# A change to a kernel

A Trainium2 kernel in Tile for eight cores. Each change is traced through the code before it is run; then its result is given, and at the end why.

## The inputs

From the reference program:

~~~python
kernel_name = 'mk_hybrid_d1_jaxref_r4_bd9baf'
~~~

The reference program's inputs, by name, type and shape, before any split over the cores:

~~~text
L0_attn_a_inputs_q: bfloat16 [4, 2048, 256]
L0_attn_a_Wq: bfloat16 [256, 256]
L0_attn_a_bq: bfloat16 [256]
L0_attn_a_Wk: bfloat16 [256, 256]
L0_attn_a_bk: bfloat16 [256]
L0_attn_a_Wv: bfloat16 [256, 256]
L0_attn_a_bv: bfloat16 [256]
L0_attn_a_Wo: bfloat16 [256, 256]
L0_attn_a_bo: bfloat16 [256]
L0_attn_b_qw: bfloat16 [256, 256]
L0_attn_b_qb: bfloat16 [256]
L0_attn_b_kw: bfloat16 [256, 256]
L0_attn_b_vw: bfloat16 [256, 256]
L0_attn_b_vb: bfloat16 [256]
L0_attn_b_ow: bfloat16 [256, 256]
L0_attn_b_ob: bfloat16 [256]
L0_attn_b_lna_w: bfloat16 [256]
L0_attn_b_lnb_w: bfloat16 [256]
L0_attn_b_lnc_w: bfloat16 [16]
L0_attn_b_lnd_w: bfloat16 [16]
L0_attn_b_lqw: bfloat16 [16, 16]
L0_attn_b_lqb: bfloat16 [16]
L0_attn_b_lkw: bfloat16 [16, 16]
L0_attn_b_lkb: bfloat16 [16]
L0_attn_b_lvw: bfloat16 [16, 16]
L0_attn_b_lvb: bfloat16 [16]
L0_ffn_Ws1: bfloat16 [256, 128]
L0_ffn_Ws2: bfloat16 [128, 256]
L0_ffn_W1: bfloat16 [8, 256, 128]
L0_ffn_W2: bfloat16 [8, 128, 256]
L0_ffn_Wr: bfloat16 [256, 8]
~~~

## The kernel

This version passes the check below. Parts that the changes do not touch are left out, as marked.

~~~python
import numpy as np
from concourse import mybir, bass
from concourse.libnrt import PhysicalAddress, get_dma_mask_from_physical, logical_to_physical_core_id
from concourse.kernels.custom_comms.operand import DstId, remote_transfer
BF = mybir.dt.bfloat16
F32 = mybir.dt.float32
AF = mybir.ActivationFunctionType
OP = mybir.AluOpType
AX = mybir.AxisListType
ET = mybir.EngineType
LN_EPS = 1e-5
P = "L0_attn_a_"
Q = "L0_attn_b_"
R = "L0_ffn_"
def input_shard_spec():
    return {}
def consts():
    c = np.zeros((128, 816), np.float32)
    c[:, 0:128] = np.eye(128)
    for p in range(128):
        h = p // 16
        c[p, 128 + 16 * h:128 + 16 * h + 16] = 1.0
# ... lines 23 to 34 left out
def route(arm, dst_rank):
    me = arm.logical % 8
    lg = arm.logical - me + dst_rank
    ps = arm.pa.phys
    pd = logical_to_physical_core_id(lg, arm.node_id_4, trn_type="TRN2") if arm.node_id_4 is not None else None
    pa = PhysicalAddress.from_phys(pd)
    mask = get_dma_mask_from_physical(ps, pd)
    return DstId(rid=arm.pa.rid, pnc=pa.pnc), mask
LOGIT_MAX = 7.0
DIFF_SUM = 22000.0
EARLY = 2
BNS = ((0, 0), (0, 1), (2, 1), (3, 1), (4, 1))
DIRECT = ((0, 0), (0, 1))
HACT = ()
POOLQ = ()
def kernel(tc, ins, outs):
# ... lines 51 to 56 left out
    with tc.sbuf_pool(name="w", bufs=1) as wp, tc.sbuf_pool(name="wk", bufs=4) as wk, \
            tc.sbuf_pool(name="sp", bufs=1) as sp, tc.psum_pool(name="ps", bufs=1) as ps:
        def W(shape, name, dt=BF):
            return wp.tile(shape, dt, name=name)
        def S(shape, name, dt=F32):
            return sp.tile(shape, dt, name=name)
        sa = ps.tile([128, 512], F32, name="sa")
# ... lines 64 to 86 left out
        def wsrc(n):
            return ins[n][:, :].rearrange("(a p) o -> p a o", p=128)
        def row(n):
            return ins[n][:].rearrange("(a o) -> a o", a=1)
        def colv(n):
            return ins[n][:].rearrange("(p o) -> p o", o=1)
# ... lines 93 to 157 left out
        PIECES = [(0, 0, 1), (1, 0, 2), (2, 0, 2), (3, 0, 2), (0, 1, 1)]
        WID = [n * 256 for k, (c, t0, n) in enumerate(PIECES)]
# ... lines 160 to 180 left out
        def run(gens):
            live = [[s, g] for s, g in gens]
            tick = 0
            while live:
                for e in list(live):
                    if e[0] <= tick:
                        try:
                            next(e[1])
                        except StopIteration:
                            live.remove(e)
                tick += 1
        def aggr_rstd(st, n, tag):
            mv = wk.tile([128, 2, 2], F32, name="mv" + tag, tag="mv" + tag)
            rs = wk.tile([128, 2], F32, name="rs" + tag, tag="rs" + tag)
            nm = wk.tile([128, 2], F32, name="nm" + tag, tag="nm" + tag)
            for t in range(n):
                ve.bn_aggr(out=mv[:, t, :], in_=st[:, t, :])
            sc.activation(rs[:, 0:n], mv[:, 0:n, 1], AF.Ln, bias=epsc[:])
            sc.activation(rs[:, 0:n], rs[:, 0:n], AF.Exp, scale=-0.5)
            ve.scalar_tensor_tensor(out=nm[:, 0:n], in0=mv[:, 0:n, 0], scalar=-1.0, in1=rs[:, 0:n], op0=OP.mult, op1=OP.mult)
            return mv, rs, nm
# ... lines 202 to 212 left out
        def gen_early(pool):
            U = [sa[:, 0:256], sa[:, 256:512]]
# ... lines 215 to 220 left out
            wc = pool.tile([128, 2, 136], F32, name="wc", tag="kv", bufs=4)
# ... lines 222 to 227 left out
        def gen_prep(pool):
            gp.tensor_copy(out=lwr[:], in_=lw[:].unsqueeze(2).broadcast_to([16, 3, 8, 16]))
            for i, rhs in enumerate((Ct, Ct, It)):
                pe.matmul(sa[:, 16 * i:16 * i + 16], lhsT=lwr[:, i, :, :].rearrange("p a b -> p (a b)"), rhs=rhs[:, 0:16], start=True, stop=True, skip_group_check=True)
            pe.matmul(sa[:, 48:50], lhsT=It, rhs=lncr[:], start=True, stop=True, skip_group_check=True)
            yield
            for i in range(3):
                ve.tensor_tensor(out=Mw[:, i, :].rearrange("p (a b) -> p a b", a=8), in0=sa[:, 16 * i:16 * i + 16].unsqueeze(1).broadcast_to([128, 8, 16]),
                                 in1=mask3, op=OP.mult)
            ve.tensor_copy(out=lcd1[:], in_=sa[:, 48:49])
            ve.scalar_tensor_tensor(out=lcds[:], in0=sa[:, 49:50], scalar=0.25, in1=lcd1[:], op0=OP.mult, op1=OP.mult)
            yield
            for i, w in enumerate((qw, kw, vw)):
                for ih in range(2):
                    for oh in range(2):
                        pe.matmul(sa[:, ih * 256 + oh * 128:ih * 256 + oh * 128 + 128], lhsT=w[:, oh, ih * 128:ih * 128 + 128], rhs=Mw[:, i, :],
                                  start=True, stop=True, skip_group_check=True)
                yield
                sc.copy(w2[i][:].rearrange("p a b -> p (a b)"), sa[:])
                yield
            for i, rhs in enumerate((Ct, Ct, It)):
                for h in range(2):
                    gg = sa[:, 2 * i + h:2 * i + h + 1]
                    pe.matmul(gg, lhsT=rhs, rhs=lb[:, i:i + 1], start=True, stop=i == 1, skip_group_check=True)
                    if i != 1:
                        pe.matmul(gg, lhsT=Mw[:, i, :], rhs=cols[:, 2 if i == 0 else 3, h:h + 1], start=False, stop=True, skip_group_check=True)
            yield
            ve.tensor_copy(out=bcol[:].rearrange("p a b -> p (a b)"), in_=sa[:, 0:6])
            yield
            tp = pool.tile([128, 2, 256], BF, name="tp", tag="tp", offset=0)
            for oh in range(2):
                for jh in range(2):
                    pe.transpose(tp[:, jh, oh * 128:oh * 128 + 128], ow[:, oh, jh * 128:jh * 128 + 128], ident)
            yield
            ve.tensor_copy(out=owT[:], in_=tp[:])
            ve.tensor_scalar(out=bce[:], in0=bcol[:, 2, :], scalar1=evf[:], scalar2=None, op0=OP.mult)
            yield
            for jh in range(2):
                for a in range(2):
                    pe.matmul(sa[:, jh * 137:jh * 137 + 137], lhsT=ow[:, a, jh * 128:jh * 128 + 128], rhs=wsc[:, a, :], start=a == 0, stop=a == 1, skip_group_check=True)
            yield
            sc.copy(ows[:].rearrange("p a b -> p (a b)"), sa[:, 0:274])
            yield
        with tc.collective(replica_groups=[list(range(8))], shared_outs=[theirs[:], flr[:]] + [r[:] for r in rbuf], sems=7) as tcc:
            with tc.psum_pool(name="pa", bufs=1) as pa:
                warm = pa.tile([128, 512], F32, name="warm", tag="kv", bufs=4)
                for i in range(17):
                    pe.matmul(warm[:], lhsT=zz[:, 0:128], rhs=zz[:], start=True, stop=True)
                kvacc = pa.tile([128, 2, 129], F32, name="kvacc")
                lastmm = [None]
                kvmm = [None] * 4
                def genA(c):
                    st = wk.tile([128, 2, 6], F32, name="sta", tag="sta")
# ... lines 281 to 285 left out
                    xn = wk.tile([128, 2, 256], BF, name="xn", tag="xn")
# ... lines 287 to 292 left out
                    tp = pa.tile([128, 2, 256], BF, name="tp", tag="tp", bufs=2)
# ... lines 294 to 299 left out
                    kp, vp = (pa.tile([128, 2, 256], F32, name=nm_, tag="kv", bufs=4) for nm_ in ("kp", "vp"))
# ... lines 301 to 307 left out
                    e = wk.tile([128, 2, 256], BF, name="e", tag="e")
# ... lines 309 to 311 left out
                    kf = wk.tile([128, 2, 256], BF, name="kf", tag="kf")
# ... lines 313 to 320 left out
                def genQ(c):
                    qp = pa.tile([128, 2, 256], F32, name="qp", tag="kv", bufs=4)
                    for h in range(2):
                        for i in range(2):
                            pe.matmul(qp[:, h, :], lhsT=wq[:, i, h * 128:h * 128 + 128], rhs=xnT[:, c, i, :], start=i == 0, stop=False, skip_group_check=True)
                        pe.matmul(qp[:, h, :], lhsT=bq[:, h * 128:h * 128 + 128], rhs=ones[:, 0:256], start=False, stop=True, skip_group_check=True)
                    yield
                    e = wk.tile([128, 2, 256], BF, name="eq", tag="eq", bufs=2)
                    sc.activation(e[:], qp[:], AF.Exp, bias=neg1[:])
                    yield
                    ve.scalar_tensor_tensor(out=qf[:, :, c * 256:c * 256 + 256], in0=e[:], scalar=1.0, in1=qp[:], op0=OP.min, op1=OP.max)
                    yield
# ... lines 333 to 347 left out
            with tc.psum_pool(name="pb", bufs=1, reuse_waits="tile") as pb:
                def MM(shape, name, dt=F32):
                    return pb.tile(shape, dt, name=name, tag="mm", bufs=2, offset=5 * 2048)
# ... lines 351 to 354 left out
                def gen_state():
                    ve.tensor_tensor(out=kvs[:], in0=mine[:], in1=theirs[:], op=OP.add)
                    ksc = S([128, 2], "ksc")
                    ve.tensor_copy(out=ksc[:], in_=kvs[:, :, 136])
                    f = ksE[:].rearrange("p a b -> p (a b)")
                    ve.tensor_copy(out=bass.AP(f.tensor, f.offset, [list(f.ap[0]), [136 * 2, 4], [136, 2], [1, 8]]),
                                   in_=kvs[:, :, 128:136].unsqueeze(1).broadcast_to([128, 4, 2, 8]))
                    for k in range(2):
                        nr = MM([128, 128], "nr")
                        for b in range(4 * k, 4 * k + 4):
                            for h in range(2):
                                nrmm[0] = pe.matmul(nr[:], lhsT=ksE[:, 2 * (b % 4) + h, :], rhs=qf[:, h, b * 128:b * 128 + 128], start=(b % 4 == 0 and h == 0), stop=(b % 4 == 3 and h == 1))
                        if k == 0:
                            wps = MM([128, 2, 256], "wps")
                            for h in range(2):
                                pe.matmul(wps[:, h, :], lhsT=kvs[:, h, 0:128], rhs=wo[:, h, :], start=True, stop=True, skip_group_check=True)
                        yield
                        rcl = wk.tile([64, 128], F32, name="rcl", tag="rcl")
                        sc.activation(rcl[:], nr[0:64, :], AF.Ln)
                        sc.activation(rcl[:], rcl[:], AF.Exp, scale=-1.0)
                        if k == 0:
                            for h in range(2):
                                ve.scalar_tensor_tensor(out=wp2[:, h, :], in0=bvo[:, h, :], scalar=ksc[:, h:h + 1], in1=wps[:, h, :], op0=OP.mult, op1=OP.add)
                        ve.tensor_scalar(out=rc[k][0:64, :], in0=rcl[:], scalar1=1e6, scalar2=None, op0=OP.min)
                        yield
                def gen_attn(k):
                    c, t0, n = PIECES[k]
                    r = pb.tile([128, 2, 256], F32, name="xr", tag="xr", bufs=2, offset=2048)
# ... lines 383 to 391 left out
                    qh = wk.tile([128, 2, 256], BF, name="qh", tag="qh")
                    o = c * 256 + t0 * 128
                    if k in POOLQ:
                        rbs = wk.tile([128, 2, 256], BF, name="rbs", tag="rbs", bufs=2)
# ... lines 396 to 405 left out
                    xb = wk.tile([128, 2, 256], BF, name="xb", tag="xb")
# ... lines 407 to 410 left out
                def gen_ffn(k, f, xb, dst):
                    c, t0, n = PIECES[k]
                    i0 = (2 * k + f) * 2 if k < 4 else 2 * f + 1
                    tp = pb.tile([128, 2, 256], BF, name="tp", tag="tp", offset=0)
# ... lines 415 to 418 left out
                    if f == 0 and k:
                        add = wk.tile([128, 2, 256], BF, name="xbo", tag="xbo")
                        ve.tensor_tensor(out=add[:, 0:n, :], in0=xb[:, 0:n, :], in1=obb[:].unsqueeze(1).broadcast_to([128, n, 256]), op=OP.add)
                    yield
                    xT = wk.tile([128, 2, 256], BF, name="xT", tag="xT")
                    sc.copy(xT[:, :, 0:n * 128], tp[:, :, 0:n * 128])
                    bns = (k, f) in BNS
                    if bns:
                        st = wk.tile([128, 2, 6], F32, name="stf", tag="stf")
                        for t in range(n):
                            ve.bn_stats(out=st[:, t, :], in_=xb[:, t, :])
                    else:
                        xq = wk.tile([128, 2, 256], BF, name="xq", tag="xq")
# ... lines 432 to 440 left out
                    mv = wk.tile([128, 2, 2], F32, name="mvf", tag="mvf")
# ... lines 442 to 447 left out
                    rl = wk.tile([128, 256], BF, name="rl", tag="rl")
# ... lines 449 to 453 left out
                    hh = wk.tile([128, 256], BF, name="hh", tag="hh")
# ... lines 455 to 460 left out
                    y = pb.tile([128, 2, 256], F32, name="y", tag="y", bufs=2, offset=3 * 2048)
# ... lines 462 to 471 left out
                    if (k, f) not in DIRECT:
                        ys = wk.tile([128, 2, 256], BF, name="ys", tag="ys", bufs=2)
# ... lines 474 to 485 left out
                def gen_special():
# ... lines 487 to 497 left out
                    ve.tensor_scalar(out=y[:], in0=r[:], scalar1=mv[:, 0:1], scalar2=rs2[:], op0=OP.subtract, op1=OP.mult)
                    yield
                    for h in range(2):
                        pe.matmul(sa[:, 224 + 16 * h:240 + 16 * h], lhsT=y[:, h * 128:h * 128 + 128], rhs=ident[:, 0:16], start=True, stop=True, skip_group_check=True)
                    yT = [S([128, 2, 16], f"yT{j}", BF) for j in range(2)]
                    for j in range(2):
                        ve.tensor_tensor(out=yT[j][:], in0=sa[:, 224:256].rearrange("p (a b) -> p a b", a=2), in1=cols[:, j, :].unsqueeze(2).broadcast_to([128, 2, 16]), op=OP.mult)
                    yield
                    yrep = S([128, 2, 8, 16], "yrep", BF)
                    gp.tensor_copy(out=yrep[:], in_=yT[1][:].unsqueeze(2).broadcast_to([128, 2, 8, 16]))
                    qk = sa[:, 0:64].rearrange("p (a b c) -> p a b c", a=2, b=2)
                    for j in range(2):
                        for o in range(2):
                            for i in range(2):
                                pe.matmul(qk[:, j, o, :], lhsT=w2[j][:, i, o * 128:o * 128 + 128], rhs=yT[j][:, i, :], start=i == 0, stop=i == 1, skip_group_check=True)
                    qks = S([128, 2, 2, 16], "qks")
                    ve.tensor_tensor(out=qks[:], in0=qk, in1=bcol[:, 0:2, :].unsqueeze(3).broadcast_to([128, 2, 2, 16]), op=OP.add)
                    yield
                    def headrstd(src, n, tag):
                        sq = S([128, n], "sq" + tag, BF)
                        ve.tensor_tensor(out=sq[:], in0=src, in1=src, op=OP.mult)
                        ss = sa[:, 64:64 + n]
                        pe.matmul(ss, lhsT=mask16, rhs=sq[:], start=True, stop=True, skip_group_check=True)
                        rr = S([128, n], "rr" + tag)
                        sc.activation(rr[:], ss, AF.Ln, scale=1.0 / 16, bias=epsc[:])
                        sc.activation(rr[:], rr[:], AF.Exp, scale=-0.5)
                        return rr
                    rqk = headrstd(qks[:].rearrange("p a b c -> p (a b c)"), 64, "0")
                    yield
                    vr = sa[:, 256:512]
                    for i in range(2):
                        pe.matmul(vr, lhsT=yrep[:, i, :, :].rearrange("p a b -> p (a b)"), rhs=w2[2][:, i, :], start=i == 0, stop=i == 1, skip_group_check=True)
                    qp = qks[:, 0, :, :]
                    kn = S([128, 2, 16], "kn", BF)
                    ve.scalar_tensor_tensor(out=kn[:], in0=rqk[:, 32:64].rearrange("p (a b) -> p a b", a=2), scalar=lcds[:], in1=qks[:, 1, :, :], op0=OP.mult, op1=OP.mult)
                    rq, q1 = rqk[:, 0:32], qp
                    VBD = S([128, 2, 128], "VBD", BF)
                    it0 = None
                    for it in range(2):
                        if it == 1:
                            ml = sa[:, 128:160]
                            pe.matmul(ml, lhsT=Mw[:, 0, :], rhs=it0[:].rearrange("p a b -> p (a b)"), start=True, stop=True, skip_group_check=True)
                            q1t = S([128, 2, 16], "q1")
                            q1 = q1t[:]
                            ve.tensor_tensor(out=q1, in0=ml.rearrange("p (a b) -> p a b", a=2), in1=qp, op=OP.add)
                            yield
                            rq = headrstd(q1t[:].rearrange("p a b -> p (a b)"), 32, "1")[:]
                            yield
                        qn = S([128, 2, 16], f"qn{it}", BF)
                        ve.tensor_tensor(out=qn[:], in0=rq.rearrange("p (a b) -> p a b", a=2), in1=q1, op=OP.mult)
                        QBD = S([128, 2, 8, 16], f"QBD{it}", BF)
                        ve.tensor_tensor(out=QBD[:], in0=qn[:].unsqueeze(2).broadcast_to([128, 2, 8, 16]), in1=mask3.unsqueeze(1).broadcast_to([128, 2, 8, 16]), op=OP.mult)
                        yield
                        lg = sa[:, 160:192].rearrange("p (a b) -> p a b", a=2)
                        for h in range(2):
                            pe.matmul(lg[:, h, :], lhsT=QBD[:, h, :, :].rearrange("p a b -> p (a b)"), rhs=kn[:, h, :], start=True, stop=True, skip_group_check=True)
                        nmx = S([128, 2], f"nmx{it}")
                        ve.tensor_reduce(out=nmx[:], in_=lg, axis=AX.X, op=OP.max, negate=True)
                        yield
                        ee = S([128, 2, 16], f"ee{it}", BF)
                        sm = S([128, 2], f"sm{it}")
                        for h in range(2):
                            sc.activation(ee[:, h, :], lg[:, h, :], AF.Exp, bias=nmx[:, h:h + 1], accum_out=sm[:, h:h + 1])
                        if it == 0:
                            tpx = pb.tile([128, 2, 256], BF, name="tp", tag="tp", offset=0)
                            for h in range(2):
                                pe.transpose(tpx[:, h, 0:128], x1o[:, h * 128:h * 128 + 128], ident)
                            sc.copy(xTs[:], tpx[:, :, 0:128])
                        if it == 0:
                            ve.tensor_tensor(out=VBD[:], in0=vr.rearrange("p (a b) -> p a b", a=2), in1=mask16.unsqueeze(1).broadcast_to([128, 2, 128]), op=OP.mult)
                        yield
                        ve.reciprocal(out=sm[:], in_=sm[:])
                        pr = S([128, 2, 16], f"pr{it}", BF)
                        ve.tensor_tensor(out=pr[:], in0=ee[:], in1=sm[:].unsqueeze(2).broadcast_to([128, 2, 16]), op=OP.mult)
                        PBD = S([128, 2, 8, 16], f"PBD{it}", BF)
                        ve.tensor_tensor(out=PBD[:], in0=pr[:].unsqueeze(2).broadcast_to([128, 2, 8, 16]), in1=mask3.unsqueeze(1).broadcast_to([128, 2, 8, 16]), op=OP.mult)
                        yield
                        for h in range(2):
                            pe.matmul(sa[:, 224 + 16 * h:240 + 16 * h], lhsT=PBD[:, h, :, :].rearrange("p a b -> p (a b)"), rhs=R16, start=True, stop=True, skip_group_check=True)
                        if it == 1:
                            zs[0] = MM([128, 276], "z")
                            for h in range(2):
                                pe.matmul(zs[0][:, 0:128], lhsT=wsc[:, h, 0:128], rhs=xTs[:, h, :], start=h == 0, stop=False, skip_group_check=True)
                        pT = S([128, 2, 16], f"pT{it}", BF)
                        ve.tensor_copy(out=pT[:], in_=sa[:, 224:256].rearrange("p (a b) -> p a b", a=2))
                        yield
                        o = sa[:, 192:224].rearrange("p (a b) -> p a b", a=2)
                        for h in range(2):
                            pe.matmul(o[:, h, :], lhsT=VBD[:, h, :], rhs=pT[:, h, :], start=True, stop=True, skip_group_check=True)
                        if it == 1:
                            ve.scalar_tensor_tensor(out=itz[:, :, 0:16], in0=o, scalar=evf[:], in1=bce[:].unsqueeze(2).broadcast_to([128, 2, 16]), op0=OP.mult, op1=OP.add)
                        itn = S([128, 2, 16], f"it{it}", BF)
                        ve.tensor_tensor(out=itn[:], in0=o, in1=bcol[:, 2, :].unsqueeze(2).broadcast_to([128, 2, 16]), op=OP.add)
                        if it == 0:
                            it0 = itn
                        yield
                    dd = S([128, 2, 16], "dd")
                    ve.tensor_tensor(out=dd[:], in0=itn[:], in1=it0[:], op=OP.subtract)
                    ve.tensor_reduce(out=dsum[:], in_=dd[:].rearrange("p a b -> p (a b)"), axis=AX.X, op=OP.add, apply_absolute_value=True)
                    ddb = S([128, 1], "ddb", BF)
                    ve.tensor_tensor(out=ddb[:], in0=dsum[:], in1=evf[:], op=OP.mult)
                    sp_ddb[0] = ddb
                    yield
                def gen_tail():
                    i0 = 2
                    z, xT, x2s = zs[0], xTs, x1o
                    xo = sa[0:16, 256:512]
                    for h in range(2):
                        pe.matmul(z[:, 0:16], lhsT=ows[:, h, 0:128], rhs=itz[:, h, 0:16], start=False, stop=h == 1, skip_group_check=True)
                    for h in range(2):
                        pe.matmul(xo, lhsT=itz[:, h, 0:16], rhs=owT[:, h, :], start=h == 0, stop=h == 1, skip_group_check=True)
                    rl = wk.tile([128, 256], BF, name="rl", tag="rl")
                    sc.activation(rl[:, 0:128], z[:, 0:128], AF.Relu)
                    ve.tensor_tensor(out=x2s[0:16, :], in0=xo, in1=x2s[0:16, :], op=OP.add)
                    st = S([128, 6], "st_t")
                    ve.bn_stats(out=st[:], in_=x2s[:])
                    hh = wk.tile([128, 256], BF, name="hh", tag="hh")
                    ve.tensor_tensor(out=hh[:, 0:128], in0=rl[:, 0:128], in1=rl[:, 0:128], op=OP.mult)
                    mv = S([128, 2], "mv_t")
                    ve.bn_aggr(out=mv[:], in_=st[:])
                    ve.tensor_scalar(out=mv[:, 1:2], in0=mv[:, 1:2], scalar1=LN_EPS, scalar2=None, op0=OP.add)
                    ve.reciprocal(out=r2[:, i0:i0 + 1], in_=mv[:, 1:2])
                    y = sa[:, 0:256]
                    pe.matmul(y, lhsT=hh[:, 0:128], rhs=ws2[:], start=True, stop=True, skip_group_check=True)
                    yield
                    ve.scalar_tensor_tensor(out=fin[0][:], in0=y, scalar=r2[:, i0:i0 + 1], in1=x2s[:], op0=OP.mult, op1=OP.add)
                    yield
                    lgm = z[:, 256:265]
                    for h in range(2):
                        pe.matmul(lgm, lhsT=xT[:, h, :], rhs=wsc[:, h, 128:137], start=h == 0, stop=False, skip_group_check=True)
                    for h in range(2):
                        pe.matmul(lgm[0:16, :], lhsT=itz[:, h, 0:16], rhs=ows[:, h, 128:137], start=False, stop=h == 1, skip_group_check=True)
                    ve.tensor_reduce(out=amx[:, i0:i0 + 1], in_=lgm[:, 0:8], axis=AX.X, op=OP.max, apply_absolute_value=True)
                    pe.matmul(sa[:, 256:257], lhsT=ones[:, 0:128], rhs=sp_ddb[0][:], start=True, stop=True, skip_group_check=True)
                    ve.tensor_scalar(out=dfl[:], in0=sa[:, 256:257], scalar1=DIFF_SUM / 4, scalar2=None, op0=OP.is_ge)
                    yield
                ov = out.rearrange("(r i p) d -> p r i d", r=8, i=8)
                ov2 = out.rearrange("(r c p t) d -> c p r (t d)", r=8, c=4, t=2)
                def send(k):
                    c, t0, n = PIECES[k]
                    for arm in tc.SwitchCoreId([ET.Pool, ET.SP], n=256):
                        me = arm.logical % 8
                        if me:
                            d, mask = route(arm, 0)
                            tcc.remote_dma_fused([remote_transfer(dst_ids=[d], dma_engine_mask=mask, remote_sem=tcc.sems[k].sem,
                                                                  src=fin[k][:], dst=rbuf[k][:, me, :])])
                        else:
                            m = sum(bin(get_dma_mask_from_physical(logical_to_physical_core_id(arm.logical + s, arm.node_id_4, trn_type="TRN2"), arm.pa.phys)).count("1") for s in range(1, 8))
                            tcc.wait_inc(tcc.sems[k], m, acquire=[rbuf[k][:]])
                            fk = fin[k][:, 0:n * 256].rearrange("p (t d) -> p t d", d=256)
                            if n == 2:
                                sy.dma_start(out=ov2[c, :, 0, :], in_=fin[k][:])
                                sy.dma_start(out=ov2[c, :, 1:8, :], in_=rbuf[k][:, 1:8, :])
                            else:
                                i = t0
                                sy.dma_start(out=ov[:, 0, i, :], in_=fk[:, 0, :])
                                sy.dma_start(out=ov[:, 1:8, i, :], in_=rbuf[k][:, 1:8, 0:256])
                def send_flags():
                    mx = S([128, 1], "mx")
                    am2 = S([128, 16], "am2")
                    ve.tensor_tensor(out=am2[:], in0=amx[:], in1=amx[:], op=OP.mult)
                    ve.tensor_tensor(out=am2[:], in0=am2[:], in1=r2[:], op=OP.mult)
                    ve.tensor_reduce(out=mx[:], in_=am2[:], axis=AX.X, op=OP.max)
                    ve.scalar_tensor_tensor(out=fls[:, 0:1], in0=mx[:], scalar=LOGIT_MAX * LOGIT_MAX, in1=dfl[:], op0=OP.is_ge, op1=OP.max)
                    for arm in tc.SwitchCoreId([ET.Pool], n=256):
                        me = arm.logical % 8
                        if me:
                            d, mask = route(arm, 0)
                            tcc.remote_dma_fused([remote_transfer(dst_ids=[d], dma_engine_mask=mask, remote_sem=tcc.sems[6].sem, src=fls[:], dst=flr[:, me, :])])
                        else:
                            m = sum(bin(get_dma_mask_from_physical(logical_to_physical_core_id(arm.logical + s, arm.node_id_4, trn_type="TRN2"), arm.pa.phys)).count("1") for s in range(1, 8))
                            tcc.wait_inc(tcc.sems[6], m, acquire=[flr[:]])
                            gp.tensor_copy(out=flg[:, 0:1], in_=fls[:, 0:1])
                            gp.tensor_copy(out=flg[:, 1:8], in_=flr[:, 1:8, 0])
                def gen_chunk(k):
                    n = PIECES[k][2]
                    x2[k] = wk.tile([128, 2, 256], BF, name="x2", tag="x2", bufs=5)
                    yield from gen_attn(k)
                    if k == 0:
                        yield from gen_ffn(k, 0, xbs[k], x1s[:].unsqueeze(1))
                        g = gen_special()
                        while True:
                            with tc.high_priority():
                                if next(g, 1):
                                    break
                            yield
                    else:
                        yield from gen_ffn(k, 0, xbs[k], x2[k])
                    if k == 0:
                        yield from gen_tail()
                        return
                    yield from gen_ffn(k, 1, x2[k], fin[k][:].rearrange("p (t d) -> p t d", d=256))
                def late(g):
                    while nrmm[0] is None:
                        yield
                    while True:
                        with tc.issue_after(nrmm[0].ins):
                            if next(g, 1):
                                return
                        yield
                for g in (gen_state(), late(gen_prep(pb)), gen_chunk(0), gen_chunk(1), gen_chunk(2), gen_chunk(3), gen_chunk(4)):
                    for _ in g:
                        pass
                for k in (1, 2, 3, 4, 0):
                    send(k)
                send_flags()
        pe.matmul(sa[0:1, 0:8], lhsT=ones[:, 0:1], rhs=flg[:], start=True, stop=True, skip_group_check=True)
        ve.tensor_reduce(out=flgi[:], in_=sa[0:1, 0:8], axis=AX.X, op=OP.max)
        need = nc.values_load(flgi[:], min_val=0, max_val=128, skip_runtime_bounds_check_because="a count of at most 128 partitions")
        with tc.If(need > 0, preferred_fallthrough_block=False):
            exact(tc, ins, x, out, locals())
def exact(tc, ins, x, out, g):
    nc = tc.nc
    ve, sc, pe, gp = nc.vector, nc.scalar, nc.tensor, nc.gpsimd
    wkv, wq, wo, ws1, ws2, wr, bkv, bq, bo2, ob2, sel, ones, zz = (g[n] for n in "wkv wq wo ws1 ws2 wr bkv bq bo2 ob2 sel ones zz".split())
    epsc, neg1, e2, ident, mask16, mask3, m9, R16 = (g[n] for n in "epsc neg1 e2 ident mask16 mask3 m9 R16".split())
    w2, bcol, cols, Mw, lcds, owT = (g[n] for n in "w2 bcol cols Mw lcds owT".split())
    xd = nc.dram_tensor("exact_x", [8192, 256], F32)
    itd = nc.dram_tensor("exact_it", [3 * 512, 32], F32)
    xd, itd = xd[:, :], itd[:, :]
    with tc.sbuf_pool(name="fb", bufs=1) as fb, tc.psum_pool(name="fbp", bufs=1) as fp:
        def S(shape, name, dt=F32):
            return fb.tile(shape, dt, name="f_" + name)
        def mmt(shape, name, dt=F32):
            return fp.tile(shape, dt, name="f_" + name)
        w1e = S([128, 8, 2, 128], "w1e", BF)
        w2e = S([128, 8, 256], "w2e", BF)
        gp.dma_start(out=w1e[:].rearrange("p e a o -> p (e a) o"), in_=ins[R + "W1"][:, :, :].rearrange("e (a p) o -> p (e a) o", p=128))
        gp.dma_start(out=w2e[:], in_=ins[R + "W2"][:, :, :].rearrange("e p o -> p e o"))
        xf = S([128, 256], "xf")
        st, mv, rs = S([128, 6], "st"), S([128, 2], "mv"), S([128, 1], "rs")
        xn, xT = S([128, 256], "xn", BF), S([128, 2, 128], "xT", BF)
        tp, big, acc = mmt([128, 2, 128], "tp", BF), mmt([128, 512], "big"), mmt([128, 256], "acc")
        u, v = S([128, 512], "u", BF), S([128, 512], "v", BF)
        def transp(src):
            for h in range(2):
                pe.transpose(tp[:, h, :], src[:, h * 128:h * 128 + 128], ident)
            ve.tensor_copy(out=xT[:], in_=tp[:])
        def ln():
            ve.bn_stats(out=st[:], in_=xf[:])
            ve.bn_aggr(out=mv[:], in_=st[:])
            sc.activation(rs[:], mv[:, 1:2], AF.Ln, bias=epsc[:])
            sc.activation(rs[:], rs[:], AF.Exp, scale=-0.5)
            ve.tensor_scalar(out=xn[:], in0=xf[:], scalar1=mv[:, 0:1], scalar2=rs[:], op0=OP.subtract, op1=OP.mult)
            transp(xn)
        def phi(dst, src):
            sc.activation(u[:, 0:256], src, AF.Exp, bias=neg1[:])
            ve.scalar_tensor_tensor(out=dst, in0=u[:, 0:256], scalar=1.0, in1=src, op0=OP.min, op1=OP.max)
        kva, kvb = S([128, 2, 136], "kva"), S([128, 2, 136], "kvb", BF)
        kf, qf, o = S([128, 256], "kf", BF), S([128, 256], "qf", BF), S([128, 256], "o", BF)
        rn = S([128, 16], "rn")
        with tc.For_i(0, 8192, 2048) as b0:
            ve.memset(kva[:], 0.0)
            with tc.For_i(0, 2048, 128) as t:
                gp.dma_start(out=xf[:], in_=x[bass.ds(b0 + t, 128), :])
                ln()
                for h in range(2):
                    pe.matmul(big[:], lhsT=xT[:, h, :], rhs=wkv[:, h, :], start=h == 0, stop=False)
                pe.matmul(big[:], lhsT=sel[:], rhs=bkv[:], start=False, stop=True)
                phi(kf[:], big[:, 0:256])
                ve.tensor_copy(out=v[:, 0:256], in_=big[:, 256:512])
                kvp = big[:, 0:272].rearrange("p (h c) -> p h c", h=2)
                for h in range(2):
                    hs = slice(h * 128, h * 128 + 128)
                    pe.matmul(kvp[:, h, 0:128], lhsT=kf[:, hs], rhs=v[:, hs], start=True, stop=True, skip_group_check=True)
                    pe.matmul(kvp[:, h, 128:136], lhsT=kf[:, hs], rhs=ones[:, 0:8], start=True, stop=True, skip_group_check=True)
                ve.tensor_tensor(out=kva[:], in0=kva[:], in1=kvp, op=OP.add)
            ve.tensor_tensor(out=kvb[:, :, 0:128], in0=kva[:, :, 0:128], in1=mask16.unsqueeze(1).broadcast_to([128, 2, 128]), op=OP.mult)
            ve.tensor_tensor(out=kvb[:, :, 128:136], in0=kva[:, :, 128:136], in1=m9[:, 0:8].unsqueeze(1).broadcast_to([128, 2, 8]), op=OP.mult)
            with tc.For_i(0, 2048, 128) as t:
                gp.dma_start(out=xf[:], in_=x[bass.ds(b0 + t, 128), :])
                ln()
                for h in range(2):
                    for i in range(2):
                        pe.matmul(big[:, h * 128:h * 128 + 128], lhsT=wq[:, i, h * 128:h * 128 + 128], rhs=xT[:, i, :], start=i == 0, stop=False, skip_group_check=True)
                    pe.matmul(big[:, h * 128:h * 128 + 128], lhsT=bq[:, h * 128:h * 128 + 128], rhs=ones[:, 0:128], start=False, stop=True, skip_group_check=True)
                phi(qf[:], big[:, 0:256])
                for h in range(2):
                    hs = slice(h * 128, h * 128 + 128)
                    pe.matmul(big[:, hs], lhsT=qf[:, hs], rhs=kvb[:, h, 0:128], start=True, stop=True, skip_group_check=True)
                    pe.matmul(big[:, 256 + 8 * h:264 + 8 * h], lhsT=qf[:, hs], rhs=kvb[:, h, 128:136], start=True, stop=True, skip_group_check=True)
                ve.tensor_scalar(out=rn[:], in0=big[:, 256:272], scalar1=1e-6, scalar2=None, op0=OP.max)
                ve.reciprocal(out=rn[:], in_=rn[:])
                ve.tensor_tensor(out=o[:].rearrange("p (a b) -> p a b", a=16), in0=big[:, 0:256].rearrange("p (a b) -> p a b", a=16),
                                 in1=rn[:].unsqueeze(2).broadcast_to([128, 16, 16]), op=OP.mult)
                transp(o)
                for h in range(2):
                    pe.matmul(acc[:], lhsT=xT[:, h, :], rhs=wo[:, h, :], start=h == 0, stop=False)
                pe.matmul(acc[:], lhsT=sel[:], rhs=bo2[:, 0:256], start=False, stop=True)
                ve.tensor_tensor(out=xf[:], in0=xf[:], in1=acc[:], op=OP.add)
                gp.dma_start(out=xd[bass.ds(b0 + t, 128), :], in_=xf[:])
        lgt, top, gate, s1 = S([128, 8], "lgt"), S([128, 8], "top"), S([128, 8], "gate"), S([128, 1], "s1")
        def ffn():
            ln()
            for h in range(2):
                pe.matmul(big[:, 0:8], lhsT=xT[:, h, :], rhs=wr[:, h, :], start=h == 0, stop=h == 1)
            ve.tensor_copy(out=lgt[:], in_=big[:, 0:8])
            ve.max(out=top[:], in_=lgt[:])
            ve.tensor_tensor(out=s1[:], in0=top[:, 1:2], in1=top[:, 0:1], op=OP.subtract)
            sc.activation(s1[:], s1[:], AF.Exp)
            ve.tensor_scalar(out=s1[:], in0=s1[:], scalar1=1.0, scalar2=None, op0=OP.add)
            ve.tensor_scalar(out=s1[:], in0=s1[:], scalar1=1.0, scalar2=None, op0=OP.is_le)
            ve.tensor_scalar(out=gate[:], in0=lgt[:], scalar1=top[:, 0:1], scalar2=s1[:], op0=OP.is_ge, op1=OP.mult)
            for e in range(9):
                for h in range(2):
                    pe.matmul(big[:, 0:128], lhsT=ws1[:, h, :] if e == 8 else w1e[:, e, h, :], rhs=xT[:, h, :], start=h == 0, stop=h == 1)
                sc.activation(u[:, 0:128], big[:, 0:128], AF.Relu)
                ve.tensor_tensor(out=v[:, 0:128], in0=u[:, 0:128], in1=u[:, 0:128], op=OP.mult)
                pe.matmul(acc[:], lhsT=v[:, 0:128], rhs=ws2[:] if e == 8 else w2e[:, e, :], start=True, stop=True)
                ve.scalar_tensor_tensor(out=xf[:], in0=acc[:], scalar=1.0 if e == 8 else gate[:, e:e + 1], in1=xf[:], op0=OP.mult, op1=OP.add)
        its = S([128, 3, 32], "its")
        dacc = S([128, 1], "dacc")
        qks, sqb, rr = S([128, 64], "qks"), S([128, 64], "sqb", BF), S([128, 64], "rr")
        y, yT = S([128, 256], "y", BF), S([128, 2, 2, 16], "yT", BF)
        yrep, kn, qn = S([128, 2, 8, 16], "yrep", BF), S([128, 2, 16], "kn", BF), S([128, 2, 16], "qn", BF)
        BD, VBD, q1 = S([128, 2, 8, 16], "BD", BF), S([128, 2, 128], "VBD", BF), S([128, 32], "q1")
        nmx, sm, ee, pT, psb, dif = S([128, 2], "nmx"), S([128, 2], "sm"), S([128, 32], "ee"), S([128, 32], "pT", BF), S([128, 32], "psb", BF), S([128, 32], "dif")
        def v2(ap):
            return ap.rearrange("p (a b) -> p a b", a=2)
        def headrstd(src, n):
            ve.tensor_tensor(out=sqb[:, 0:n], in0=src, in1=src, op=OP.mult)
            pe.matmul(acc[:, 0:n], lhsT=mask16, rhs=sqb[:, 0:n], start=True, stop=True)
            sc.activation(rr[:, 0:n], acc[:, 0:n], AF.Ln, scale=1.0 / 16, bias=epsc[:])
            sc.activation(rr[:, 0:n], rr[:, 0:n], AF.Exp, scale=-0.5)
        def blockdiag(src):
            ve.tensor_tensor(out=BD[:], in0=v2(src).unsqueeze(2).broadcast_to([128, 2, 8, 16]), in1=mask3.unsqueeze(1).broadcast_to([128, 2, 8, 16]), op=OP.mult)
        onef = S([128, 128], "onef")
        ve.memset(onef[:], 1.0 / 2097152)
        lim, brk = S([128, 1], "lim"), S([128, 1], "brk")
        itz = S([128, 2, 128], "itz", BF)
        ve.memset(itz[:], 0.0)
        itn, obm = S([128, 32], "itn"), S([128, 256], "obm")
        ve.memset(obm[:], 0.0)
        with tc.For_i(0, 2):
            with tc.For_i(0, 8192, 128) as t:
                gp.dma_start(out=xf[:], in_=xd[bass.ds(t, 128), :])
                ve.tensor_tensor(out=xf[:], in0=xf[:], in1=obm[:], op=OP.add)
                ffn()
                ve.tensor_copy(out=o[:], in_=xf[:])
                gp.dma_start(out=xd[bass.ds(t, 128), :], in_=xf[:])
                gp.dma_start(out=out[bass.ds(t, 128), :], in_=o[:])
            ve.memset(dacc[:], 0.0)
            pe.matmul(acc[:], lhsT=sel[:], rhs=ob2[:], start=True, stop=True)
            ve.tensor_copy(out=obm[:], in_=acc[:])
            with tc.For_i(0, 4) as b:
                gp.dma_start(out=xf[:], in_=xd[bass.ds(b * 2048, 128), :])
                ve.bn_stats(out=st[:], in_=xf[:])
                ve.bn_aggr(out=mv[:], in_=st[:])
                sc.activation(rs[:], mv[:, 1:2], AF.Ln, scale=1.0 + LN_EPS, bias=e2[:])
                sc.activation(rs[:], rs[:], AF.Exp, scale=-0.5)
                ve.tensor_scalar(out=y[:], in0=xf[:], scalar1=mv[:, 0:1], scalar2=rs[:], op0=OP.subtract, op1=OP.mult)
                transp(y)
                for j in range(2):
                    ve.tensor_tensor(out=yT[:, j, :, :], in0=xT[:, :, 0:16], in1=cols[:, j, :].unsqueeze(2).broadcast_to([128, 2, 16]), op=OP.mult)
                ve.tensor_copy(out=yrep[:], in_=yT[:, 1, :, :].unsqueeze(2).broadcast_to([128, 2, 8, 16]))
                for j in range(2):
                    for h in range(2):
                        for i in range(2):
                            pe.matmul(big[:, 32 * j + 16 * h:32 * j + 16 * h + 16], lhsT=w2[j][:, i, h * 128:h * 128 + 128], rhs=yT[:, j, i, :], start=i == 0, stop=i == 1, skip_group_check=True)
                ve.tensor_tensor(out=qks[:].rearrange("p (a b) -> p a b", a=4), in0=big[:, 0:64].rearrange("p (a b) -> p a b", a=4),
                                 in1=bcol[:, 0:2, :].rearrange("p a b -> p (a b)").unsqueeze(2).broadcast_to([128, 4, 16]), op=OP.add)
                headrstd(qks[:], 64)
                ve.scalar_tensor_tensor(out=kn[:], in0=v2(rr[:, 32:64]), scalar=lcds[:], in1=v2(qks[:, 32:64]), op0=OP.mult, op1=OP.mult)
                for i in range(2):
                    pe.matmul(acc[:], lhsT=yrep[:, i, :, :].rearrange("p a b -> p (a b)"), rhs=w2[2][:, i, :], start=i == 0, stop=i == 1)
                ve.tensor_tensor(out=VBD[:], in0=v2(acc[:]), in1=mask16.unsqueeze(1).broadcast_to([128, 2, 128]), op=OP.mult)
                ve.tensor_copy(out=q1[:], in_=qks[:, 0:32])
                ve.memset(itn[:], 0.0)
                with tc.For_i(0, 3) as it:
                    ve.tensor_copy(out=psb[:], in_=itn[:])
                    pe.matmul(acc[:, 0:32], lhsT=Mw[:, 0, :], rhs=psb[:], start=True, stop=True)
                    ve.tensor_tensor(out=q1[:], in0=acc[:, 0:32], in1=q1[:], op=OP.add)
                    headrstd(q1[:], 32)
                    ve.tensor_tensor(out=qn[:], in0=v2(rr[:, 0:32]), in1=v2(q1[:]), op=OP.mult)
                    blockdiag(qn[:].rearrange("p a b -> p (a b)"))
                    for h in range(2):
                        pe.matmul(big[:, 16 * h:16 * h + 16], lhsT=BD[:, h, :, :].rearrange("p a b -> p (a b)"), rhs=kn[:, h, :], start=True, stop=True, skip_group_check=True)
                    ve.tensor_reduce(out=nmx[:], in_=v2(big[:, 0:32]), axis=AX.X, op=OP.max, negate=True)
                    for h in range(2):
                        sc.activation(ee[:, 16 * h:16 * h + 16], big[:, 16 * h:16 * h + 16], AF.Exp, bias=nmx[:, h:h + 1], accum_out=sm[:, h:h + 1])
                    ve.reciprocal(out=sm[:], in_=sm[:])
                    ve.tensor_tensor(out=v2(psb[:]), in0=v2(ee[:]), in1=sm[:].unsqueeze(2).broadcast_to([128, 2, 16]), op=OP.mult)
                    blockdiag(psb[:])
                    for h in range(2):
                        pe.matmul(big[:, 16 * h:16 * h + 16], lhsT=BD[:, h, :, :].rearrange("p a b -> p (a b)"), rhs=R16, start=True, stop=True, skip_group_check=True)
                    ve.tensor_copy(out=pT[:], in_=big[:, 0:32])
                    for h in range(2):
                        pe.matmul(big[:, 16 * h:16 * h + 16], lhsT=VBD[:, h, :], rhs=pT[:, 16 * h:16 * h + 16], start=True, stop=True, skip_group_check=True)
                    ve.tensor_tensor(out=v2(itn[:]), in0=v2(big[:, 0:32]), in1=bcol[:, 2, :].unsqueeze(2).broadcast_to([128, 2, 16]), op=OP.add)
                    gp.dma_start(out=itd[bass.ds(it * 512 + b * 128, 128), :], in_=itn[:])
                for i in range(2):
                    gp.dma_start(out=its[:, i, :], in_=itd[bass.ds(b * 128 + i * 512, 128), :])
                ve.tensor_tensor(out=dif[:], in0=its[:, 1, :], in1=its[:, 0, :], op=OP.subtract)
                ve.tensor_reduce(out=s1[:], in_=dif[:], axis=AX.X, op=OP.add, apply_absolute_value=True)
                ve.tensor_tensor(out=dacc[:], in0=dacc[:], in1=s1[:], op=OP.add)
            pe.matmul(acc[:, 0:1], lhsT=onef[:], rhs=dacc[:], start=True, stop=True)
            ve.tensor_scalar(out=lim[:], in0=acc[:, 0:1], scalar1=0.1, scalar2=0.01, op0=OP.mult, op1=OP.add)
            ve.tensor_tensor(out=brk[:], in0=acc[:, 0:1], in1=lim[:], op=OP.is_lt)
            with tc.For_i(0, 4) as b:
                for i in range(1, 3):
                    gp.dma_start(out=its[:, i, :], in_=itd[bass.ds(b * 128 + i * 512, 128), :])
# ... lines 899 to 906 left out
~~~

## The check

Each version is built for the chip and then run in the instruction-level simulator with its race detector on. The run must end, and the outputs must be finite and agree with the reference within bounds. A version can fail by a data race, a semaphore race, a deadlock, NaN or inf, wrong values, a read of memory that it has not written, or a refusal by the build. The simulator fills memory that was never written with NaN and refuses most reads of bytes that still belong to an earlier tile. Tile gives a tile its slot at its first write; tiles of one tag take their slots in the order in which the code first writes them, while other ready work may be reordered; a deadlock over slots is found when the kernel is built.

## Change 1, to the kernel above

~~~diff
--- before.py
+++ after.py
@@ -695,7 +695,7 @@
                             if next(g, 1):
                                 return
                         yield
-                for g in (gen_state(), late(gen_prep(pb)), gen_chunk(0), gen_chunk(1), gen_chunk(2), gen_chunk(3), gen_chunk(4)):
+                for g in (gen_state(), gen_chunk(1), late(gen_prep(pb)), gen_chunk(0), gen_chunk(2), gen_chunk(3), gen_chunk(4)):
                     for _ in g:
                         pass
                 for k in (1, 2, 3, 4, 0):
~~~

### Trace

1. The diff has one hunk, in the tuple of generators. `gen_chunk(1)` moves from fourth place to second, so the order becomes state, chunk 1, prep, chunk 0, chunks 2, 3, 4. No shape, index, semaphore or engine is altered. What changes is trace order on the PSUM tags `tp` (offset 0), `xr` (offset 2048, 2 bufs), `y` (offset 3*2048, 2 bufs) and `mm` (offset 5*2048, 2 bufs), on the `wk` tags, and relative to the use of `sa`.

2. How are the generators run? `for _ in g: pass` exhausts each before the next starts, so there is no interleaving: chunk 1 is traced completely, then prep, then chunk 0. Python state must therefore exist by then. `late` spins on `while nrmm[0] is None`, and `nrmm[0]` is set inside `gen_state`, still first, so that loop ends at once.

3. Does chunk 1 read anything that prep writes? `gen_prep` is printed whole. It writes `lwr`, `Mw`, `lcd1`, `lcds`, `w2`, `bcol`, `owT`, `bce`, `ows`, `sa` and a `tp` tile. The printed readers of these values are `gen_special` (`Mw`, `lcds`, `w2`, `bcol`, `bce`), `gen_tail` (`ows`, `owT`) and `exact`. All stay after prep, because chunk 0 still follows it. The printed lines of `gen_ffn` read `xb`, `obb` and the tiles of the call. Closed for printed lines; parts of `gen_attn` and `gen_ffn` are left out.

4. Does chunk 1 read anything from chunk 0? Its call is `gen_ffn(k, 0, xbs[k], x2[k])` with k=1, then `gen_ffn(k, 1, x2[k], fin[k]...)`. `x2[1]` is created in `gen_chunk(1)` itself. The special results `zs[0]`, `xTs`, `x1o`, `itz` and `sp_ddb[0]` are printed as read only in special and tail, all under `if k == 0`. `obb` is read by chunk 1 and is written by no printed line of prep, special or tail. Its writer is not printed, nor is that of `xbs`; no printed link to chunk 0 appears.

5. Are the inputs of attention ready? `gen_state` writes `wp2` and `rc[k]` for k = 0 and 1, and it remains before chunk 1. `qf` comes from `genQ`, in the earlier pool block. This is the same producer set under either order.

6. Can tag `tp`, with one slot, cycle? New first-write order: chunk 1 f=0, chunk 1 f=1, prep, chunk 0 f=0, `tpx` of special, chunk 2. Chunk 1's tile is released after `sc.copy(xT...)`, which needs only its own transposes. Prep's is released after `ve.tensor_copy(out=owT[:], in_=tp[:])`. Each holder finishes without a later tile of the tag, so the chain runs forward.

7. Tag `mm`, two slots: `nr`, `wps`, `nr` come first in state, and the readers that free them are `rcl` and `wp2` in the same generator. The long holder is `z`, written in special at it=1 and released after `lgm` in tail. Special and tail are contiguous inside chunk 0, with no ffn call of another chunk traced between them. Nothing that `z` needs now follows it: chunk 1 has moved ahead and chunks 2 to 4 remain behind.

8. Do the `wk` rings overrun? `x2` has five bufs for five calls. `xb` has four for five chunks: now chunk 1 takes the first, and the fifth allocation, chunk 4, waits for a released one. Chunk 1's `xb` is consumed by its own ffn pass, and chunk 0's by the f=0 call and possibly special, both before chunk 4. No wait on a future reader follows.

9. Is accumulation state disturbed? The Trainium skill's PSUM page says `first_mm` clears bits over the 2 KiB bank and the written quadrants. Prep and special accumulate in `sa`, whose tile is in pool `ps`; the printed chunk tiles sit in pool `pb`. The open group in `z` starts in special and ends in tail with `start=False`; chunk 1's matmuls are now traced before it opens. Those groups stay intact.

10. Do flag columns clash? For k=1, `i0` is 4 and 6, two columns each; k=0 uses 0 and 2; k=4 uses 1 and 3; k=2 begins at 8. Distinct columns make order irrelevant. Sends still follow all chunks, in `(1, 2, 3, 4, 0)`, with `tcc.sems[k]`, so the semaphore counts are unaltered.

11. Does `issue_after` create a back edge? It ties prep's TensorE instructions to the last `nr` matmul, which precedes both chunk 1 and prep. The edges point forward.

12. Weighing: no fault was found. The riskiest access is chunk 1's pass through the single `tp` slot before prep's `tp` tile, closed by `sc.copy(xT[:, :, 0:n * 128], tp[:, :, 0:n * 128])`. The remaining doubt is an unprinted read in `gen_attn` or `gen_ffn`. The forecast is a pass, with only the timing shifted.

Verdict before the run: it passes the check (chance of passing: 90 in 100).

### Result

The version passed the check.

## Why change 1 passed

A near version read memory that it had not written, or went out of bounds:

~~~text
concourse.bass_interp.WorkerFailure: Worker process crashed during simulation: 1 (exit code 1), 2 (exit code 1), 5 (exit code 1), 6 (exit code 1), 7 (exit code 1), 8 (exit code 1)
Worker 1 raised RuntimeError: Attempt to read data for sbuf tensor w20_231 (id: 71) accessed memory that's uninitialized
(The other workers' errors are in this exception's `raised`, and on stderr.)
~~~

From that version to this one:

~~~diff
--- before.py
+++ after.py
@@ -696,5 +696,5 @@
                                 return
                         yield
-                for g in (gen_state(), gen_chunk(0), gen_chunk(1), late(gen_prep(pb)), gen_chunk(2), gen_chunk(3), gen_chunk(4)):
+                for g in (gen_state(), gen_chunk(1), late(gen_prep(pb)), gen_chunk(0), gen_chunk(2), gen_chunk(3), gen_chunk(4)):
                     for _ in g:
                         pass
~~~

The rule comes from the code: everything `gen_special` reads from `gen_prep` must be written earlier in trace order. The generators are exhausted one after another, so the tuple order is that order. Chunk 0 alone runs `gen_special` and `gen_tail`, which read `w2`, `bcol`, `Mw`, `lcds`, `bce`, `owT` and `ows`; only prep is printed writing them, for example `sc.copy(w2[i][:].rearrange("p a b -> p (a b)"), sa[:])`.

The near version placed `gen_chunk(0)` ahead of `late(gen_prep(pb))`. In `gen_special`, whose opening lines are left out, the first printed read of a prep result is `pe.matmul(qk[:, j, o, :], lhsT=w2[j][:, i, o * 128:o * 128 + 128], ...)` with j=0. The message names `w20_231`, which is likely `w2[0]`, although the line creating the tile is left out. A read traced before any write has no writer to wait for, so the simulator meets uninitialized bytes.

This version keeps `late(gen_prep(pb)), gen_chunk(0)` in that order and moves only `gen_chunk(1)` forward. For k=1, `gen_chunk` takes neither the special nor the tail branch, and no printed line of its path reads a prep result. `gen_state` still comes first, so `nrmm[0]` is set before `late` tests it.

On a chip. No chip run of this version is shown, and a pass in the simulator leaves that open.

The trace in hindsight. Step 3 decided it: it listed what prep writes, found the readers in `gen_special`, `gen_tail` and `exact`, and noted that chunk 0 still follows prep. The slot orders of steps 6 to 8 and the columns of step 10 (4 and 6 for k=1, 0 and 2 for k=0, 1 and 3 for k=4, from 8 for k=2) recount correctly.

Step 12 named the `tp` slot as the riskiest access, while the near run points to the `w2` read that step 3 had closed. Steps 3 and 4 rested partly on left-out lines of `gen_attn` and `gen_ffn`; the pass settles, for the simulator, that chunk 1 reads nothing there that is still unwritten.

To carry over. When generators that are exhausted in turn are reordered, list every tile each one writes and check that each reader, including branches taken by only one chunk such as `if k == 0`, still comes after its writer.
